# A change to a kernel

A Trainium2 kernel in raw Bass. Each change is traced through the code before it is run; then its result is given, and at the end why.

## The inputs

The reference program's inputs, by name, type and shape:

~~~text
x: float32 [32, 64, 128]
ctx_1024: float32 [32, 64, 128]
L0_xattn_Wq: float32 [128, 128]
L0_xattn_bq: float32 [128]
L0_xattn_Wk: float32 [128, 128]
L0_xattn_bk: float32 [128]
L0_xattn_Wv: float32 [128, 128]
L0_xattn_bv: float32 [128]
L0_xattn_Wo: float32 [128, 128]
L0_xattn_bo: float32 [128]
L0_ffn_w_gate: float32 [128, 8]
L0_ffn_w_g: float32 [8, 128, 176]
L0_ffn_w_u: float32 [8, 128, 176]
L0_ffn_w_d: float32 [8, 176, 128]
L1_xattn_Wq: float32 [128, 128]
L1_xattn_bq: float32 [128]
L1_xattn_Wk: float32 [128, 128]
L1_xattn_bk: float32 [128]
L1_xattn_Wv: float32 [128, 128]
L1_xattn_bv: float32 [128]
L1_xattn_Wo: float32 [128, 128]
L1_xattn_bo: float32 [128]
L1_ffn_gate_w: float32 [128, 8]
L1_ffn_W1: float32 [8, 128, 512]
L1_ffn_b1: float32 [8, 512]
L1_ffn_W2: float32 [8, 512, 128]
L1_ffn_b2: float32 [8, 128]
~~~

## The kernel

This version passes the check below. Parts that the changes do not touch are left out, as marked.

~~~python
import itertools
from contextlib import ExitStack
import numpy as np
import concourse.bass as bass
from concourse import mybir
F32 = mybir.dt.float32
F16 = mybir.dt.float16
BF16 = mybir.dt.bfloat16
U32 = mybir.dt.uint32
ALU = mybir.AluOpType
ACT = mybir.ActivationFunctionType
AX = mybir.AxisListType
# ... lines 13 to 15 left out
D = 128
HEADS = 16
HD = D // HEADS
# ... lines 19 to 23 left out
EXPERTS = 8
# ... lines 25 to 34 left out
WSCALE = 1024.0
ASCALE = 16.0
ROW = D + 4
SLOTS = 2048
ST = 256
MT = 23
LOADS = 4
OUTS = 8
# ... lines 43 to 49 stand in the diff
def build(nc, a, out):
    tokens = a["x"].shape[0] * a["x"].shape[1]
    TILES = tokens // P
    GROUPS = TILES // G
    GT = G * P
    with ExitStack() as ctx:
# ... lines 56 to 91 left out
        b2_rows = sb("b2_rows", [P, EXPERTS, D], F16)
# ... lines 93 to 111 left out
        wg, wu, wd = (w0_flat[:, 2 * HID0 * n:2 * HID0 * (n + 1)].rearrange("p (i f) -> p i f", i=2) for n in range(3))
# ... lines 113 to 121 left out
        b2_raw = q_T[0:33, :, :].rearrange("p i n -> p (i n)").bitcast(F32)[:, 0:EXPERTS * D].rearrange("p (e d) -> p e d", e=EXPERTS)
        b2_hi = q_T[0:33, 1, 0:EXPERTS * D].rearrange("p (e d) -> p e d", e=EXPERTS)
# ... lines 124 to 146 left out
        m_T = carve([2, P], BF16)
# ... lines 148 to 156 left out
        act_f = carve([4, GT], F32)
        gated = carve([4, GT], F32)
        hid = carve([4, 2, GT], F16)
        combT = carve([tokens], F16)
        fx = carve([GROUPS, G * P], F32)
        xTa = carve([2, tokens], F16)
# ... lines 163 to 171 left out
        comb = carve([TILES, EXPERTS], F32)
        comb_words = used[0]
        comb16 = carve([TILES, P], F16)
# ... lines 175 to 180 left out
        place = carve([TILES, 2], F32).bitcast(U32)
# ... lines 182 to 195 left out
                                            fx[:, 2:4, :].rearrange("p g (m h d) -> p (g m) h d", m=2, h=2)) for n in range(4)]
        ps = ctx.enter_context(nc.psum_tensor("ps", [P, 8, 512], F32))
        half_bank = [ps[:, b, :].bitcast(F16) for b in range(8)]
# ... lines 199 to 211 stand in the diff
        SUM = [F[1][f"sum{n}"] for n in range(GROUPS)]
        sorted_rows = nc.dram_tensor("sorted_rows", (EXPERTS * SLOTS + ST, ROW), U32).ap()
        expert_sums = nc.dram_tensor("expert_sums", (2 * SLOTS + MT * ST, D), F32).ap()
        w_in = [a["L0_ffn_w_g"].rearrange("e d m -> d e m"), a["L0_ffn_w_u"].rearrange("e d m -> d e m"),
                a["L0_ffn_w_d"].rearrange("e m d -> (e m) d").rearrange("(j p) d -> p j d", p=P)]
        w_out = [wg, wu, wd]
# ... lines 218 to 227 left out
        def alive(t):
            return not isinstance(t, int) or 0 <= t < TILES
        def part_chosen(t):
            return next((p for p, (t0, t1) in enumerate(SORT_PARTS) if t == t1 + 2), None)
# ... lines 232 to 324 left out
        def _(act):
# ... lines 326 to 328 left out
            def weights_high(l):
                act.wait_ge(s["wt_ps"], l + 1)
                nc.scalar.activation(wq32[:, l, :], ps[:, 6, 0:P], ACT.Copy, scale=ASCALE).then_inc(s["wt_hi"], 1)
                nc.scalar.activation(wo32[:, l, :], ps[:, 6, 3 * P:4 * P], ACT.Copy, scale=ASCALE).then_inc(s["wt_hi"], 1)
                nc.scalar.activation(wT[:, 0, 4 * l + 1:4 * l + 4, :], ps[:, 6, P:4 * P].rearrange("p (a b) -> p a b", a=3),
                                     ACT.Copy, scale=ASCALE).then_inc(s["wt_hi"], 1)
# ... lines 335 to 339 left out
            def values_high(l, j):
                act.wait_ge(KV["v_ps"], 2 * GROUPS * l + j + 1)
                for h2 in range(2):
                    hi, lo, f = value_parts(j, h2)
                    nc.scalar.activation(hi, f, ACT.Copy).then_inc(KV["v_hi"], 1)
            def turned_queries(l, g):
# ... lines 346 to 348 left out
                nc.scalar.activation(xT32[:, g % 2, :], ps[:, 6, :], ACT.Copy).then_inc(KV["xt"], 1)
# ... lines 350 to 354 left out
            def split_high(n):
                c, r = n // 2, slice(n % 2 * HID0 // 2, (n % 2 + 1) * HID0 // 2)
                act.wait_ge(s["ch0_in"], 16 * 3)
                nc.scalar.activation(w_out[c][:, 0, r], w_stage0[c][:, r], ACT.Copy, scale=WSCALE).then_inc(s["ch_hi"], 1)
            def attention(l):
                q = A
                def step(t):
# ... lines 362 to 364 left out
                        values_high(1, 7)
                    if alive(t + 1):
                        act.wait_ge(q["p_ps"], 2 * T + 3)
# ... lines 368 to 381 stand in the diff
                        nc.scalar.activation(oT[:, (t - 1) % 2, :], ps[:, 7, 0:P], ACT.Copy).then_inc(q["ot"], 1)
                    if l == 1 and alive(t - 3):
                        turned_rows(t - 3)
                    if alive(t + 2):
                        for h in range(2):
                            act.wait_ge(q["fold"], 2 * T + 5 + h)
                            positive_wait(act, q["p_ps"], 2 * T + 1 + h)
                            nc.scalar.activation(probs[:, t % 2, h * HALF:(h + 1) * HALF], ps[:, 2 * (t % 2) + h, :], ACT.Exp,
                                                 scale=float(HD) ** -0.5 / ASCALE ** 2).then_inc(q["ex"], 1)
                    if alive(t + 1):
                        positive_wait(act, q["p_lop"], T)
                        nc.scalar.activation(p_f[:, (t + 1) % 2, :], ps[:, 5, :], ACT.Copy).then_inc(q["p_f"], 1)
                    if l == 1 and alive(t - 2):
# ... lines 395 to 404 left out
            def rows_normalise(j):
                act.wait_ge(F[1]["nm"], j + 1)
                nc.scalar.activation(rows32[:, j, 0:D], x[:, j, :], ACT.Identity, bias=shift[:, j:j + 1], scale=rstd[:, j:j + 1]).then_inc(F[1]["xh"], 1)
            def turned_rows(j):
# ... lines 409 to 411 left out
                nc.scalar.activation(xT_now[:, j % 2, :], ps[:, 6, 3 * P:4 * P], ACT.Copy).then_inc(q["xt_hi"], 1)
            def routing_high(q, p):
                t0, t1 = PARTS[p]
                act.wait_ge(q["xt_ps"], p + 1)
                nc.scalar.activation(xTa[:, 0, t0 * P:t1 * P], ps[:, part_bank[p], 0:(t1 - t0) * P], ACT.Copy).then_inc(q["xt_hi"], 1)
            def sort_rows():
                q = F[1]
                for t in range(TILES + 1, TILES + 4):
                    if alive(t - 2):
                        rows_normalise(t - 2)
                    if alive(t - 3):
                        turned_rows(t - 3)
# ... lines 424 to 449 stand in the diff
                        nc.scalar.activation(w12[:, 0, c, :], w_stage[:, c % 2, :], ACT.Copy, scale=WSCALE).then_inc(s["ch_hi"], 1)
            def experts1():
                q = F[1]
                def slots_high(j):
                    act.wait_ge(q["slots_ps"], j + 1)
                    positive_wait(act, q["up"], 2 * j - 2)
                    nc.scalar.activation(xs_T[:, j % 2, 0, :], ps[:, 4 + j % 2, 0:ST], ACT.Copy).then_inc(q["xs_hi"], 1)
                def weigh(j):
                    act.wait_ge(q["down"], j + 1)
                    positive_wait(act, SO[j % OUTS], 32 * (j // OUTS))
                    nc.scalar.activation(ys[j % OUTS], ps[:, 6 + j % 2, 0:ST].rearrange("p (h d) -> p h d", h=2), ACT.Copy,
                                         scale=1 / WSCALE).then_inc(q["y"], 1)
                act.wait_ge(q["b1_ps"], 1)
                nc.scalar.activation(b1_now[:, :, :], ps[:, 3, 0:STEPS1 * MT].rearrange("p (f j) -> p f j", f=STEPS1), ACT.Copy).then_inc(q["b1"], 1)
                slots_high(0)
                slots_high(1)
                act.wait_ge(q["b1"], 1)
                for j in range(MT):
                    for u in range(2):
                        n = 2 * j + u
                        act.wait_ge(q["up"], n + 1)
                        positive_wait(act, q["lo"], n - 3)
                        for f in range(2):
                            nc.scalar.activation(act_f[:, n % 4, f * ST:(f + 1) * ST], ps[:, n % 4, f * ST:(f + 1) * ST], ACT.Gelu,
                                                 bias=b1_now[:, 2 * u + f, j:j + 1], scale=1 / WSCALE).then_inc(q["act"], 1)
# ... lines 475 to 486 left out
                for g in range(GROUPS):
                    act.wait_ge(SUM[g], 32)
                    for t in range(G * g, G * g + G):
                        nc.scalar.activation(sums[:, 1, t, :], sums[:, 1, t, :], ACT.Copy, scale=prob[:, t, 1:2]).then_inc(q["wq"], 1)
            weights_high(0)
            act.wait_ge(s["col_ps"], 1)
            nc.scalar.activation(cols[:, :], ps[:, 5, 0:P], ACT.Copy)
            nc.scalar.activation(bias16[:, :], ps[:, 5, N_B1:N_B1 + 6], ACT.Copy, scale=ASCALE).then_inc(s["cols"], 1)
            act.wait_ge(s["cols"], 1)
            act.wait_ge(s["zero"], 3)
            def context_high(g):
                act.wait_ge(s["ct_ps"], g + 1)
                nc.scalar.activation(ctx_T[:, 0, g * GT:(g + 1) * GT], ps[:, g % 2, :], ACT.Copy).then_inc(s["ct_hi"], 1)
# ... lines 500 to 530 left out
        def _(pool):
# ... lines 532 to 538 left out
            def rstds(t, width, n, slot=0):
# ... lines 540 to 543 left out
                nc.gpsimd.tensor_tensor(rstd[:, bass.ds(t, width)], mv[:, bass.ds(t, width), 1:2].rearrange("p a o -> p (a o)"),
                                        minus_half[:, 0:1].broadcast_to([P, width]), ALU.pow).then_inc(s["rs"], width)
            def row_normalise(l, t):
                pool.wait_ge(s["rs"], 2 * l * TILES + G * (t // G + 1))
                nc.gpsimd.tensor_scalar(fx[:, row_slot(l, t // G), (t % G) * P:(t % G + 1) * P], x[:, t, :], mv[:, t, 0:1], rstd[:, t:t + 1],
                                        ALU.subtract, ALU.mult).then_inc(KV["xh"], 1)
# ... lines 550 to 553 left out
            def attention(l):
                q = A
                def step(t):
                    T = TILES * l + t
                    if l == 1 and alive(t - 2):
                        j = t - 2
                        pool.wait_ge(s["ag"], j + 3 * TILES + 1)
                        nc.gpsimd.tensor_tensor(rstd[:, j:j + 1], mv[:, j, 1:2], minus_half[:, 0:1], ALU.pow).then_inc(s["rs"], 1)
                    if l == 0 and alive(t - 2):
                        j = t - 2
                        rstds(j, 1, j + TILES, j % 2)
                        if j < POOL_ROWS:
                            pool.wait_ge(s["rs"], j + (2 * l + 1) * TILES + 1)
                            nc.gpsimd.tensor_scalar(rows_now[j // G][:, j % G * P:(j % G + 1) * P], x[:, j, :], mv[:, j, 0:1], rstd[:, j:j + 1],
                                                    ALU.subtract, ALU.mult).then_inc(F[l]["xh"], 1)
                    if alive(t + 3):
                        v = (t + 3) % 2
                        pool.wait_ge(q["mx"], 2 * T + 8)
                        positive_wait(pool, q["mt_ps"], T + 2)
# ... lines 573 to 577 left out
                    if alive(t + 1):
# ... lines 579 to 588 left out
            def scatter(t):
                q = F[1]
                if t == 0:
                    pool.wait_ge(q["tok"], 1)
                pool.wait_ge(q["place"], next(p for p, (t0, t1) in enumerate(SORT_PARTS) if t0 <= t < t1) + 1)
                pool.wait_ge(q["xh"], t + 1)
                for c in range(2):
# ... lines 596 to 606 stand in the diff
            pool.wait_ge(s["zero"], 4)
            pool.wait_ge(s["ones"], 2)
            for g in range(GROUPS):
# ... lines 610 to 616 stand in the diff
                pool.wait_ge(q["hi"], n + 1)
                nc.gpsimd.tensor_tensor(hid[:, n % 4, 1, :], gated[:, n % 4, :], hid[:, n % 4, 0, :],
                                        ALU.subtract).then_inc(q["lo"], 1)
                g, k = divmod(n - 6, STEPS0)
# ... lines 621 to 633 left out
            for j in range(MT):
                pool.wait_ge(q["gate"], j + 1)
# ... lines 636 to 640 left out
        def _(dve):
# ... lines 642 to 654 left out
            def weights_low(l):
                dve.wait_ge(s["wt_hi"], 3 * l + 3)
                nc.vector.scalar_tensor_tensor(wT[:, 1, 4 * l + 1:4 * l + 4, :].rearrange("p a b -> p (a b)"), ps[:, 6, P:4 * P], ASCALE,
                                               wT[:, 0, 4 * l + 1:4 * l + 4, :].rearrange("p a b -> p (a b)"),
                                               ALU.mult, ALU.subtract).then_inc(s["wt_lo"], 1)
# ... lines 660 to 666 left out
            def output_bias():
                dve.wait_ge(s["bo_ps"], 1)
                for r in (0, 32):
                    nc.vector.scalar_tensor_tensor(bias_sum[r:r + 1, :, :], bias_raw[r:r + 1, :, :], ASCALE ** 2,
                                                   ps[r:r + 1, 6, 0:2 * P].rearrange("p (l d) -> p l d", l=2), ALU.mult, ALU.add).then_inc(s["bo"], 1)
# ... lines 672 to 713 left out
            def attention(l):
# ... lines 715 to 717 left out
                def statistics(t):
                    dve.wait_ge(q["res"], TILES * l + t + 1)
# ... lines 720 to 728 left out
                        nc.vector.tensor_scalar(mv[:, t, 1:2], mv_now[:, t % 2, 1:2], EPS, None, ALU.add).then_inc(s["ag"], 1)
                def row_shift(t):
                    dve.wait_ge(s["rs"], t + 3 * TILES + 1)
                    nc.vector.scalar_tensor_tensor(shift[:, t:t + 1], mv_now[:, t % 2, 0:1], -1.0, rstd[:, t:t + 1],
                                                   ALU.mult, ALU.mult).then_inc(F[1]["nm"], 1)
                def step(t):
# ... lines 735 to 743 left out
                    if alive(t - 1):
# ... lines 745 to 749 left out
                        for b in range(PER_TILE):
                            rows = slice(64 * b, 64 * b + 64)
                            nc.vector.tensor_tensor(
                                o_n[rows, u, :].rearrange("p (a h v) -> p a h v", h=2, v=HD), o[rows, :, b, :, 0:HD],
                                rden[rows, u, :].rearrange("p (a h o) -> p a h o", h=2, o=1).broadcast_to([64, PAIRS, 2, HD]),
                                ALU.mult).then_inc(q["on"], 1)
# ... lines 756 to 759 left out
                    if alive(t + 1):
                        dve.wait_ge(q["p_hi"], 2 * T + 3)
                        positive_wait(dve, q["o_ps"], T)
                        nc.vector.tensor_tensor(pT[:, (t + 1) % 2, 1, 0:4, :].rearrange("p a b -> p (a b)"), ps[:, 4, :],
                                                pT[:, (t + 1) % 2, 0, 0:4, :].rearrange("p a b -> p (a b)"), ALU.subtract).then_inc(q["p_lo"], 1)
                    if alive(t - 2):
# ... lines 766 to 774 stand in the diff
                        rank(F[l], 0)
                    if l == 0 and t == TILES:
                        rank(F[l], 2)
                    if alive(t + 3):
# ... lines 779 to 784 left out
                    if alive(t - 1):
                        dve.wait_ge(q["y_ps"], T)
                        nc.vector.scalar_tensor_tensor(x[:, t - 1, :], ps[:, 7, P:2 * P], inv, x[:, t - 1, :], ALU.mult, ALU.add).then_inc(q["res"], 1)
                    if l == 1 and alive(t - 2):
# ... lines 789 to 808 left out
            def choose(i):
                q = F[1]
                t0, t1 = SORT_PARTS[i]
                r, n = slice(t0, t1), t1 - t0
                c = 320 + EXPERTS * (t0 % 4)
                dve.wait_ge(q["lg_ps"], t1)
                nc.vector.tensor_copy(logits[:, r, :], ps[:, 7, c:c + n * EXPERTS].rearrange("p (t e) -> p t e", e=EXPERTS)).then_inc(q["lg"], 1)
                dve.wait_ge(q["lg"], i + 1)
                for t in range(t0, t1):
                    nc.vector.max(top_v[:, t, :], logits[:, t, :]).then_inc(q["top"], 1)
                for t in range(t0, t1):
                    dve.wait_ge(q["top"], t + 1)
                    nc.vector.max_index(top_i[:, t, :], top_v[:, t, :], logits[:, t, :]).then_inc(q["idx"], 1)
                dve.wait_ge(q["idx"], t1)
                nc.vector.tensor_copy(rows32[:, r, D:D + 2], top_i[:, r, 0:2]).then_inc(q["rk"], 1)
                dve.wait_ge(q["rk"], next(rank_steps))
                nc.vector.tensor_tensor(pick[:, r, :, :], iota8[:, :].unsqueeze(1).unsqueeze(1).broadcast_to([P, n, 2, EXPERTS]),
                                        rows32[:, r, D:D + 2].unsqueeze(3).broadcast_to([P, n, 2, EXPERTS]), ALU.is_equal).then_inc(q["rk"], 1)
                dve.wait_ge(q["rk"], next(rank_steps))
                nc.vector.tensor_tensor(chosen16[:, r, :], pick[:, r, 0, :], pick[:, r, 1, :], ALU.add).then_inc(q["a16"], 1)
            def locate(i):
                q = F[1]
                t0, t1 = SORT_PARTS[i]
# ... lines 832 to 834 left out
                nc.vector.tensor_tensor(ranked[:, 0:n, :], ps[:, 7, 352:352 + n * EXPERTS].rearrange("p (t e) -> p t e", e=EXPERTS),
                                        base.unsqueeze(1).broadcast_to([P, n, EXPERTS]), ALU.add).then_inc(q["rk"], 1)
                nc.vector.tensor_tensor(bases[:, (i + 1) % 2, :], ps[:, 7, 384:392], base, ALU.add).then_inc(q["bs"], 1)
                dve.wait_ge(q["rk"], next(rank_steps))
                nc.vector.tensor_tensor(picked[:, 0:n, :, :], pick[:, r, :, :], ranked[:, 0:n, :].unsqueeze(2).broadcast_to([P, n, 2, EXPERTS]),
                                        ALU.mult).then_inc(q["rk"], 1)
                dve.wait_ge(q["rk"], next(rank_steps))
                with nc.allow_low_precision(reason="row numbers, whole and below 2 ** 15"):
                    nc.vector.tensor_reduce(place[:, r, :], picked[:, 0:n, :, :], axis=AX.X, op=ALU.add).then_inc(q["place"], 1)
                dve.wait_ge(q["place"], i + 1)
                dve.wait_ge(q["bs"], i + 1)
            def sort_rows():
# ... lines 847 to 857 left out
                nc.vector.tensor_tensor(prob[:, :, 1], prob[:, :, 1], prob[:, :, 0], ALU.mult).then_inc(q["pr"], 1)
            def tile_table(q):
                over_e = lambda ap: ap.unsqueeze(1).broadcast_to([P, MT, EXPERTS])
                over_t = lambda ap: ap.unsqueeze(2).broadcast_to([P, MT, EXPERTS])
                nc.vector.tensor_tensor(counts, bases[:, len(SORT_PARTS) % 2, :], first_row, ALU.subtract).then_inc(q["rk"], 1)
                dve.wait_ge(q["rk"], next(rank_steps))
                nc.vector.tensor_tensor(spans, counts.unsqueeze(2).broadcast_to([P, EXPERTS, 8]),
                                        multiples.unsqueeze(1).broadcast_to([P, EXPERTS, 8]), ALU.is_gt).then_inc(q["rk"], 1)
                dve.wait_ge(q["rk"], next(rank_steps))
                nc.vector.tensor_reduce(tiles_of, spans, axis=AX.X, op=ALU.add).then_inc(q["rk"], 1)
                dve.wait_ge(q["rk"], next(rank_steps))
                nc.vector.tensor_tensor(spans, upto, tiles_of.unsqueeze(1).broadcast_to([P, EXPERTS, EXPERTS]), ALU.mult).then_inc(q["rk"], 1)
                dve.wait_ge(q["rk"], next(rank_steps))
                nc.vector.tensor_reduce(ends, spans, axis=AX.X, op=ALU.add).then_inc(q["rk"], 1)
                dve.wait_ge(q["rk"], next(rank_steps))
                nc.vector.tensor_tensor(passed, over_t(tile_id), over_e(ends), ALU.is_ge).then_inc(q["rk"], 1)
                dve.wait_ge(q["rk"], next(rank_steps))
                nc.vector.tensor_reduce(tile_e, passed, axis=AX.X, op=ALU.add).then_inc(q["rk"], 1)
                dve.wait_ge(q["rk"], next(rank_steps))
                nc.vector.tensor_scalar(expert_i, tile_e, EXPERTS - 1.0, None, ALU.min).then_inc(q["tbl"], 1)
                nc.vector.tensor_tensor(weighed, passed, over_e(tiles_of), ALU.mult).then_inc(q["rk"], 1)
                dve.wait_ge(q["rk"], next(rank_steps))
                nc.vector.tensor_reduce(tile_n, weighed, axis=AX.X, op=ALU.add).then_inc(q["rk"], 1)
                dve.wait_ge(q["rk"], next(rank_steps))
                nc.vector.scalar_tensor_tensor(tile_n, tile_n, -float(ST), tile_first, ALU.mult, ALU.add).then_inc(q["rk"], 1)
                dve.wait_ge(q["rk"], next(rank_steps))
                nc.vector.scalar_tensor_tensor(tile_row, tile_e, float(SLOTS), tile_n, ALU.mult, ALU.add).then_inc(q["rk"], 1)
                dve.wait_ge(q["rk"], next(rank_steps))
                nc.vector.tensor_scalar(row_i, tile_row, float(EXPERTS * SLOTS), None, ALU.min).then_inc(q["tbl"], 1)
                nc.vector.tensor_scalar(own_e, tile_e, EXPERTS - 1.0, lane, ALU.min, ALU.is_equal).then_inc(q["tbl"], 1)
            def chunk0_low(n):
                c, r = n // 2, slice(n % 2 * HID0 // 2, (n % 2 + 1) * HID0 // 2)
                dve.wait_ge(s["ch_hi"], n + 1)
                nc.vector.scalar_tensor_tensor(w_out[c][:, 1, r], w_stage0[c][:, r], WSCALE, w_out[c][:, 0, r],
# ... lines 892 to 898 stand in the diff
                rank(q, 3)
                rank(q, 4)
                dve.wait_ge(q["top"], TILES)
# ... lines 902 to 906 left out
                for c in range(2):
                    nc.vector.tensor_tensor(one_hot[:, c, :, :], iota8[:, :].unsqueeze(1).broadcast_to([P, TILES, EXPERTS]),
                                            top_f[:, :, c:c + 1].broadcast_to([P, TILES, EXPERTS]), ALU.is_equal).then_inc(q["oh"], 1)
# ... lines 910 to 914 left out
                nc.vector.tensor_tensor(prob[:, :, 1], prob[:, :, 1], prob[:, :, 0], ALU.mult).then_inc(q["pr"], 1)
                dve.wait_ge(q["pr"], 4)
                dve.wait_ge(q["oh"], 2)
                for c in range(2):
                    nc.vector.tensor_tensor(one_hot[:, c, :, :], one_hot[:, c, :, :],
                                            prob[:, :, c:c + 1].broadcast_to([P, TILES, EXPERTS]), ALU.mult).then_inc(q["oh"], 1)
# ... lines 921 to 933 stand in the diff
                                        ALU.subtract, ALU.mult).then_inc(F[l]["xd"], 1)
            def rank(q, p):
                t0, t1 = PARTS[p]
                dve.wait_ge(q["lg_ps"], p + 1)
                nc.vector.tensor_scalar(logits[:, t0:t1, :], ps[:, part_bank[p], 0:(t1 - t0) * EXPERTS].rearrange("p (t e) -> p t e", e=EXPERTS),
                                        1 / WSCALE, None, ALU.mult).then_inc(q["lg"], 1)
                dve.wait_ge(q["lg"], p + 1)
                for t in range(t0, t1):
                    nc.vector.max(top_v[:, t, :], logits[:, t, :]).then_inc(q["top"], 1)
                for t in range(t0, t1):
                    dve.wait_ge(q["top"], t + 1)
                    nc.vector.max_index(top_i[:, t, :], top_v[:, t, :], logits[:, t, :]).then_inc(q["idx"], 1)
            def low(q, p):
                t0, t1 = PARTS[p]
                dve.wait_ge(q["xt_hi"], p + 1)
                nc.vector.tensor_tensor(xTa[:, 1, t0 * P:t1 * P], ps[:, part_bank[p], 0:(t1 - t0) * P], xTa[:, 0, t0 * P:t1 * P],
                                        ALU.subtract).then_inc(q["xt_lo"], 1)
            def experts0():
# ... lines 952 to 962 stand in the diff
                            c = 4 * ((n - h) // K0) + CHUNK_STEPS.index((n - h) % K0)
                            dve.wait_ge(s["ch_hi"], PIECES + c + 1)
                            r = slice(h * M1, (h + 1) * M1)
                            nc.vector.scalar_tensor_tensor(w12[:, 1, c, r], w_stage[:, c % 2, r], WSCALE, w12[:, 0, c, r],
                                                           ALU.mult, ALU.subtract).then_inc(s["ch_lo"], 1)
                    if n > STEPS0 and (n - 4) % STEPS0 == 0:
                        residual0(n // STEPS0 - 1)
            def residual0(g):
                q = F[0]
                dve.wait_ge(q["down"], STEPS0 * (g + 1))
                nc.vector.scalar_tensor_tensor(
                    x[:, G * g:G * g + G, :].rearrange("p t d -> p (t d)"), ps[:, 6 + g % 2, :], 1 / WSCALE,
                    x[:, G * g:G * g + G, :].rearrange("p t d -> p (t d)"), ALU.mult, ALU.add).then_inc(q["res"], 1)
                n = 2 * TILES + G * g
                dve.wait_ge(q["res"], g + 2)
# ... lines 978 to 984 left out
            def experts1():
                q = F[1]
                def arrive(j):
                    m = j % LOADS
                    dve.wait_ge(q["xs_hi"], j + 1)
                    nc.vector.tensor_tensor(xs_T[:, j % 2, 1, :], ps[:, 4 + j % 2, 0:ST], xs_T[:, j % 2, 0, :], ALU.subtract).then_inc(q["xs_lo"], 1)
                    dve.wait_ge(LD[m], 16 * (j // LOADS + 1))
                    nc.vector.tensor_scalar(own[:, j % 2, :], slots32[:, m, :, D], tile_e[:, j:j + 1], -float(SLOTS), ALU.is_equal, ALU.mult).then_inc(q["rk"], 1)
                    dve.wait_ge(q["rk"], next(rank_steps))
                    nc.vector.tensor_tensor(to_now[:, j % 2, :], own[:, j % 2, :], slots32[:, m, :, D + 2], ALU.add).then_inc(q["rk"], 1)
                    dve.wait_ge(q["rk"], next(rank_steps))
                    nc.vector.tensor_tensor(to_row[:, j, :], to_now[:, j % 2, :], spare_row[:, j, :], ALU.min).then_inc(q["gate"], 1)
                dve.wait_ge(q["tbl"], 3)
                arrive(0)
                arrive(1)
                for j in range(MT):
                    for u in range(2):
# ... lines 1002 to 1004 left out
                        nc.vector.tensor_copy(hid1[:, n % 8, 0, :], act_f[:, n % 4, :]).then_inc(q["hi"], 1)
                        dve.wait_ge(q["hi"], n + 1)
                        nc.vector.tensor_tensor(hid1[:, n % 8, 1, :], act_f[:, n % 4, :], hid1[:, n % 8, 0, :], ALU.subtract).then_inc(q["lo"], 1)
# ... lines 1008 to 1010 left out
                for g in range(GROUPS):
                    dve.wait_ge(SUM[g], 32)
                    for t in range(G * g, G * g + G):
                        nc.vector.scalar_tensor_tensor(x[:, t, :], sums[:, 0, t, :], prob[:, t, 0:1], x[:, t, :], ALU.mult, ALU.add).then_inc(q["add"], 1)
# ... lines 1015 to 1060 left out
        def _(pe):
            def three(dst, lhs, rhs, start=True, stop=True, **kw):
                pe.matmul(dst, lhs[0], rhs[0], start=start, stop=False, **kw)
                pe.matmul(dst, lhs[0], rhs[1], start=False, stop=False, **kw)
                return pe.matmul(dst, lhs[1], rhs[0], start=False, stop=stop, **kw)
# ... lines 1066 to 1225 left out
            def sort_step(t):
                q = F[1]
                i = part_ranked(t)
                if i is not None:
                    pe.wait_ge(q["a16"], i + 1)
                    t0, t1 = SORT_PARTS[i]
                    for j in range(t0, t1):
# ... lines 1233 to 1236 left out
                    for j in range(t0, t1):
                        mm = pe.matmul(ps[:, 7, 384:392], every16[:, :], chosen16[:, j, :], start=(j == t0), stop=(j == t1 - 1))
                    mm.then_inc(q["rk_ps"], 1)
                if alive(t - 3):
# ... lines 1241 to 1244 left out
            def sort_rows():
                for t in range(TILES + 1, TILES + 4):
                    bank7_read(t)
                    if alive(t - 3):
# ... lines 1249 to 1251 left out
            def turn_part(l, p):
                q = F[l]
                t0, t1 = PARTS[p]
# ... lines 1255 to 1260 left out
                for t in range(t0, t1):
                    if t < POOL_ROWS:
                        pe.wait_ge(q["xh"], t + 1)
                    else:
                        pe.wait_ge(q["xd"], t - POOL_ROWS + 1)
                    mm = pe.transpose(ps[:, part_bank[p], (t - t0) * P:(t - t0 + 1) * P], rows_now[t // G][:, t % G * P:(t % G + 1) * P], ident[:, :])
                mm.then_inc(q["xt_ps"], 1)
            def part_logits(l, p):
                q = F[l]
                t0, t1 = PARTS[p]
                pe.wait_ge(s["small_lo"], 1)
                pe.wait_ge(q["xt_lo"], p + 1)
                for t in range(t0, t1):
                    r = slice(t * P, (t + 1) * P)
                    mm = three(ps[:, part_bank[p], (t - t0) * EXPERTS:(t - t0 + 1) * EXPERTS], (xTa[:, 0, r], xTa[:, 1, r]),
                               (gate_w[:, l, 0, :], gate_w[:, l, 1, :]))
                mm.then_inc(q["lg_ps"], 1)
            def routing(l):
                q = F[l]
                turn_part(l, 3)
                turn_part(l, 4)
                part_logits(l, 3)
                part_logits(l, 4)
                pe.wait_ge(q["lg"], 4)
# ... lines 1285 to 1291 stand in the diff
                    if t % 8 == 7:
                        mm.then_inc(q["ct_ps"], 1)
            def down(dst, h, w, first, last):
                for t in range(G):
                    r = slice(t * P, (t + 1) * P)
                    mm = three(dst[:, r], (h[:, 0, r], h[:, 1, r]), w, start=first and t == 0, stop=last, skip_group_check=True)
# ... lines 1298 to 1301 left out
                tok = slice(1024 * i + GT * (k // STEPS0), 1024 * i + GT * (k // STEPS0) + GT)
                return i, k, f, tok
            def gate_up(n):
                i, k, f, tok = place0(n)
# ... lines 1306 to 1312 stand in the diff
                for n in range(N0 + LAG0):
                    if n < N0:
                        _, k, f, tok = place0(n)
                        if n >= 2:
                            gate_up(n)
                        if n == K0:
                            pe.wait_ge(q["ct_a"], 1)
                        positive_wait(pe, q["gt"], n - 1)
                        pe.matmul(ps[:, 4 + k % 2, :], expert_rows[:, f], combT[:, tok], start=True, stop=True).then_inc(q["up"], 1)
                    elif n > N0:
                        project_keys(1, n - N0 - 1)
                    if n >= LAG0:
# ... lines 1325 to 1327 left out
                        if f == 0 and g >= 2:
                            pe.wait_ge(q["res"], g)
                        down(ps[:, 6 + g % 2, :], hid[:, j % 4, :, :],
                             (wd[:, 0, f * P:(f + 1) * P], wd[:, 1, f * P:(f + 1) * P]), f == 0, f == STEPS0 - 1).then_inc(q["down"], 1)
            def experts1():
                q = F[1]
                def turn(j):
                    pe.wait_ge(LD[j % LOADS], 16 * (j // LOADS + 1))
                    positive_wait(pe, q["xs_lo"], j - 1)
                    for h in range(2):
                        mm = pe.transpose(ps[:, 4 + j % 2, h * P:(h + 1) * P], slots32[:, j % LOADS, h, 0:D], ident[:, :])
                    mm.then_inc(q["slots_ps"], 1)
                def up(j, e):
                    pe.wait_ge(q["xs_lo"], j + 1)
                    for u in range(2):
                        n = 2 * j + u
                        positive_wait(pe, q["act"], 2 * (n - 3))
                        for f2 in range(2):
                            f = 2 * u + f2
                            fs = slice(f * P, (f + 1) * P)
                            mm = three(ps[:, n % 4, f2 * ST:(f2 + 1) * ST], (w1[:, 0, e, fs], w1[:, 1, e, fs]),
                                       (xs_T[:, j % 2, 0, :], xs_T[:, j % 2, 1, :]))
                        mm.then_inc(q["up"], 1)
                def down(j, e):
                    positive_wait(pe, q["y"], j - 1)
                    dst = [ps[:, 6 + j % 2, h * P:(h + 1) * P] for h in range(2)]
                    for h in range(2):
                        pe.matmul(dst[h], two_rows[:, :], b2_rows[:, e, :], start=(h == 0), stop=False, skip_group_check=True)
                    for f in range(STEPS1):
# ... lines 1357 to 1360 left out
                        for h in range(2):
                            r = slice((2 * (f % 2) + h) * P, (2 * (f % 2) + h + 1) * P)
                            mm = three(dst[h], (hid1[:, n % 8, 0, r], hid1[:, n % 8, 1, r]), w,
                                       start=False, stop=(f == STEPS1 - 1), skip_group_check=True)
                    mm.then_inc(q["down"], 1)
                pe.wait_ge(q["tbl"], 1)
# ... lines 1367 to 1422 left out
    two = np.zeros((P, P), np.float16)
    two[[0, 32]] = 1
# ... lines 1425 to 1437 left out
    earlier = (lane < np.arange(P)[None, :]).astype(np.float16)
# ... lines 1439 to 1455 left out
~~~

## The check

Each version is built for the chip and then run in the instruction-level simulator with its race detector on. The run must end, and the outputs must be finite and agree with the reference within bounds. A version can fail by a data race, a semaphore race, a deadlock, NaN or inf, wrong values, a read of memory that it has not written, or a refusal by the build. The simulator fills memory that was never written with NaN and refuses most reads of bytes that still belong to an earlier tile. The race detector takes semaphore waits and drains, with what follows from them, as order. Queue order serves between TensorE's matmuls and transposes, except in the row-tile case below; on another engine it does not order a compute instruction's write after an earlier compute instruction's read, whatever the distance. It also counts as data races, when nothing orders them, two engines on one PSUM bank and 32-partition quadrant, reads included; two matmuls from different row tiles of one tiling mode into one bank and quadrant; and two Pool instructions in which different Q7 cores both read or both write the same 16 partitions, the cores being counted from each operand's start partition. A wait on an engine's compute instruction covers its earlier compute instructions. Most reads of SBUF or PSUM bytes last written under another tensor's name are refused, padding included.

## Change 1, to the kernel above

~~~diff
--- before.py
+++ after.py
@@ -43,7 +43,7 @@
 FILLS = 16
 SORT_PARTS = ((0, 4), (4, 8), (8, 10), (10, 12), (12, 14), (14, 15), (15, 16))
 TABLE = 192
-HI_ROW, LO_ROW, HI2_ROW = 0, 32, 64
+HI_ROW, LO_ROW = 0, 32
 def positive_wait(eng, sem, value):
     if not isinstance(value, int) or value > 0:
         eng.wait_ge(sem, value)
@@ -199,13 +199,13 @@
         m_bank = ps[:, 7, 2 * P:2 * P + P // 2].bitcast(BF16)
         PARTS = ((0, 4), (4, 8), (8, 12), (12, 15), (15, 16))
         part_bank = (0, 1, 2, 3, 5)
-        POOL_ROWS = 12
+        POOL_ROWS = 15
         s = sems("ld_x0 ld_x1 ld_x2 ld_x3 ld_c0 ld_c1 ld_c2 ld_c3 ld_w0 ld_w1 ld_k ld_s col_ps cols ids ones wt_ps wt_hi wt_lo ct_ps ct_hi ct_lo "
                  "small_hi small_lo zero st agg ag rs out_d ch0_in ch_in0 ch_in1 ch_hi ch_lo init bv bo_ps bo b2")
         KV = sems("k_ps k_hi k_lo v_ps v_hi v_lo kd0 kd1 xh xt_ps xt q_ps q_hi q_lo", "_kv")
         A = sems("s_half s_ps mx mh ml mt_ps mt fold ex p_ps p_hi p_f p_lo p_lop o_ps rd on ot_ps ot y_ps res", "_a")
         F = [sems("xh xt_ps xt_hi lg_ps lg top idx ex pr up act hi lo down "
-                  + ("xd xt_lo oh cb c16 ct_ps ct_a ct_d res t1 gt", "a16 rk_ps rk bs place tbl b1_ps b1 slots_ps xs_hi xs_lo gate y "
+                  + ("gu xd xt_lo oh cb c16 ct_ps ct_a ct_d res t1 gt", "a16 rk_ps rk bs place tbl b1_ps b1 slots_ps xs_hi xs_lo gate y "
                      "tok nm wq sc ld0 ld1 ld2 ld3 so0 so1 so2 so3 so4 so5 so6 so7 sum0 sum1 sum2 sum3 add")[l], f"_f{l}") for l in range(2)]
         LD = [F[1][f"ld{n}"] for n in range(LOADS)]
         SO = [F[1][f"so{n}"] for n in range(OUTS)]
@@ -368,14 +368,14 @@
                         positive_wait(act, q["o_ps"], T)
                         nc.scalar.activation(pT[:, (t + 1) % 2, 0, 0:4, :], ps[:, 4, :].rearrange("p (a b) -> p a b", a=4),
                                              ACT.Copy).then_inc(q["p_hi"], 1)
+                    if alive(t + 2):
+                        act.wait_ge(q["mt_ps"], T + 3)
+                        positive_wait(act, q["fold"], 2 * T + 2)
+                        nc.scalar.activation(m_T[:, t % 2, :], m_bank, ACT.Copy).then_inc(q["mt"], 1)
                     if alive(t + 1):
                         act.wait_ge(q["p_ps"], 2 * T + 4)
                         nc.scalar.activation(pT[:, (t + 1) % 2, 0, 4:8, :], ps[:, 5, :].rearrange("p (a b) -> p a b", a=4),
                                              ACT.Copy).then_inc(q["p_hi"], 1)
-                    if alive(t + 2):
-                        act.wait_ge(q["mt_ps"], T + 3)
-                        positive_wait(act, q["fold"], 2 * T + 2)
-                        nc.scalar.activation(m_T[:, t % 2, :], m_bank, ACT.Copy).then_inc(q["mt"], 1)
                     if alive(t - 1):
                         act.wait_ge(q["ot_ps"], T)
                         positive_wait(act, q["y_ps"], T - 2)
@@ -424,26 +424,34 @@
                 act.wait_ge(q["pr"], 1)
                 nc.scalar.activation(prob[:, :, 1], diff, ACT.Exp).then_inc(q["ex"], 1)
                 nc.scalar.activation(act_warm[:, 1:2], minus_half[:, :], ACT.Gelu)
+            def output_bias_rows():
+                act.wait_ge(s["b2"], 32)
+                nc.scalar.activation(b2_rows[0:1, :, :], b2_raw[0:1, :, :], ACT.Copy, scale=WSCALE)
+                nc.scalar.activation(b2_hi[32:33, :, :], b2_raw[32:33, :, :], ACT.Copy, scale=WSCALE).then_inc(s["b2"], 1)
+                act.wait_ge(s["b2"], 33)
+                nc.scalar.activation(b2_raw[32:33, :, :], b2_raw[32:33, :, :], ACT.Copy, scale=WSCALE).then_inc(s["b2"], 1)
             def routing(l):
                 q = F[l]
+                output_bias_rows()
                 routing_high(q, 3)
                 routing_high(q, 4)
                 act.wait_ge(q["pr"], 1)
                 nc.scalar.activation(prob[:, :, 1], diff, ACT.Exp).then_inc(q["ex"], 1)
                 nc.scalar.activation(act_warm[:, l:l + 1], minus_half[:, :], ACT.Silu)
-                act.wait_ge(q["ct_ps"], 2)
-                nc.scalar.activation(combT[:, tokens // 2:tokens], half_bank[7], ACT.Copy).then_inc(q["ct_a"], 1)
             def experts0():
                 q = F[0]
                 for n in range(N0 + 1):
                     if n < N0:
-                        act.wait_ge(q["up"], n + 1)
+                        act.wait_ge(q["gu"], n + 1)
                         positive_wait(act, q["gt"], n - 3)
                         nc.scalar.activation(act_f[:, n % 4, :], ps[:, n % 2, :], ACT.Silu, scale=1 / WSCALE).then_inc(q["act"], 1)
                     if n >= 1:
                         act.wait_ge(q["gt"], n)
                         positive_wait(act, q["down"], n - 4)
                         nc.scalar.activation(hid[:, (n - 1) % 4, 0, :], gated[:, (n - 1) % 4, :], ACT.Copy).then_inc(q["hi"], 1)
+                    if n == 3:
+                        act.wait_ge(q["ct_ps"], 2)
+                        nc.scalar.activation(combT[:, tokens // 2:tokens], half_bank[7], ACT.Copy).then_inc(q["ct_a"], 1)
                     if n % K0 in CHUNK_STEPS:
                         c = 4 * (n // K0) + CHUNK_STEPS.index(n % K0)
                         act.wait_ge((s["ch_in0"], s["ch_in1"])[c % 2], 16 * (c // 2 + 1))
@@ -596,11 +604,7 @@
                     nc.gpsimd.indirect_dma_start(out=sorted_rows, out_offset=bass.IndirectOffsetOnAxis(ap=place[:, t, c:c + 1], axis=0),
                                                  in_=rows32[:, t, :].bitcast(U32), in_offset=None).then_inc(q["sc"], 16)
             def output_bias_rows():
-                pool.wait_ge(s["b2"], 32)
-                nc.gpsimd.tensor_scalar(b2_rows[0:1, :, :], b2_raw[0:1, :, :], WSCALE, None, ALU.mult)
-                nc.gpsimd.tensor_scalar(b2_hi[32:33, :, :], b2_raw[32:33, :, :], WSCALE, None, ALU.mult).then_inc(s["b2"], 1)
-                pool.wait_ge(s["b2"], 33)
-                nc.gpsimd.tensor_scalar(b2_raw[32:33, :, :], b2_raw[32:33, :, :], WSCALE, None, ALU.mult).then_inc(s["b2"], 1)
+                pool.wait_ge(s["rs"], 2 * TILES)
                 pool.wait_ge(s["b2"], 34)
                 nc.gpsimd.tensor_tensor(b2_rows[32:33, :, :], b2_raw[32:33, :, :], b2_hi[32:33, :, :], ALU.subtract).then_inc(s["b2"], 1)
                 pool.wait_ge(s["b2"], 35)
@@ -610,7 +614,6 @@
                 rstds(G * g, G, G * g, g % 2 * G)
                 queries_normalise(g)
             attention(0)
-            pool.wait_ge(s["rs"], 2 * TILES)
             output_bias_rows()
             q = F[0]
             for n in range(N0):
@@ -766,9 +769,6 @@
                         statistics(t - 2)
                     if l == 0 and t == TILES - 2:
                         low(F[l], 0)
-                    if l == 0 and t == TILES:
-                        normalise(l, TILES - 4)
-                        normalise(l, TILES - 3)
                     if l == 0 and t == TILES - 2:
                         low(F[l], 1)
                     if l == 0 and t == TILES - 1:
@@ -892,7 +892,6 @@
                                                ALU.mult, ALU.subtract).then_inc(s["ch_lo"], 1)
             def routing(l):
                 q = F[l]
-                normalise(l, TILES - 2)
                 normalise(l, TILES - 1)
                 low(q, 3)
                 low(q, 4)
@@ -921,13 +920,18 @@
                 dve.wait_ge(q["oh"], 4)
                 nc.vector.tensor_tensor(comb, one_hot[:, 0, :, :], one_hot[:, 1, :, :], ALU.add).then_inc(q["cb"], 1)
                 dve.wait_ge(q["cb"], 1)
-                for col in (HI_ROW, HI2_ROW):
-                    nc.vector.tensor_copy(comb16[:, :, col:col + EXPERTS], comb).then_inc(q["c16"], 1)
-                dve.wait_ge(q["c16"], 2)
+                nc.vector.tensor_copy(comb16[:, :, HI_ROW:HI_ROW + EXPERTS], comb).then_inc(q["c16"], 1)
+                dve.wait_ge(q["c16"], 1)
                 nc.vector.tensor_tensor(comb16[:, :, LO_ROW:LO_ROW + EXPERTS], comb, comb16[:, :, HI_ROW:HI_ROW + EXPERTS],
                                         ALU.subtract).then_inc(q["c16"], 1)
+                activated(0)
                 dve.wait_ge(q["ct_ps"], 1)
                 nc.vector.tensor_copy(combT[:, 0:tokens // 2], half_bank[6]).then_inc(q["ct_d"], 1)
+            def activated(n):
+                q = F[0]
+                dve.wait_ge(q["act"], n + 1)
+                nc.vector.scalar_tensor_tensor(act_f[:, n % 4, :], ps[:, 2 + n % 2, :], 1 / WSCALE, act_f[:, n % 4, :],
+                                               ALU.mult, ALU.mult).then_inc(q["t1"], 1)
             def normalise(l, t):
                 dve.wait_ge(s["rs"], t + (1 + (2 * l + 1) * TILES))
                 nc.vector.tensor_scalar(rows_now[t // G][:, t % G * P:(t % G + 1) * P], x[:, t, :], mv[:, t, 0:1], rstd[:, t:t + 1],
@@ -952,11 +956,11 @@
                 q = F[0]
                 nc.vector.memset(wait_carrier[:, :], 0.0).then_inc(q["res"], 1)
                 for n in range(N0):
-                    dve.wait_ge(q["act"], n + 1)
-                    nc.vector.scalar_tensor_tensor(act_f[:, n % 4, :], ps[:, 2 + n % 2, :], 1 / WSCALE, act_f[:, n % 4, :],
-                                                   ALU.mult, ALU.mult).then_inc(q["t1"], 1)
+                    if n > 0:
+                        activated(n)
                     dve.wait_ge(q["t1"], n + 1)
                     positive_wait(dve, q["lo"], n - 3)
+                    dve.wait_ge(q["up"], n + 1)
                     nc.vector.tensor_tensor(gated[:, n % 4, :], ps[:, 4 + n % 2, :], act_f[:, n % 4, :], ALU.mult).then_inc(q["gt"], 1)
                     for h in range(2):
                         if (n - h) % K0 in CHUNK_STEPS:
@@ -1285,7 +1289,7 @@
                 pe.wait_ge(s["ch_lo"], PIECES)
                 gate_up(0)
                 gate_up(1)
-                pe.wait_ge(q["c16"], 3)
+                pe.wait_ge(q["c16"], 2)
                 for t in range(TILES):
                     c = (t % 8) * P
                     mm = pe.transpose(half_bank[6 + t // 8][:, c:c + P], comb16[:, t, :], ident16[:, :])
@@ -1306,7 +1310,7 @@
                 xs = (xTa[:, 0, tok], xTa[:, 1, tok])
                 positive_wait(pe, F[0]["gt"], n - 1)
                 three(ps[:, k % 2, :], (wg[:, 0, f], wg[:, 1, f]), xs)
-                three(ps[:, 2 + k % 2, :], (wu[:, 0, f], wu[:, 1, f]), xs)
+                three(ps[:, 2 + k % 2, :], (wu[:, 0, f], wu[:, 1, f]), xs).then_inc(F[0]["gu"], 1)
             def experts0():
                 q = F[0]
                 pe.wait_ge(q["ct_d"], 1)
~~~

### Trace

1. The hunks, in order.
- `HI2_ROW` is dropped.
- `POOL_ROWS` goes from 12 to 15, and a semaphore `gu` is added to `F[0]`.
- ACT attention: the `m_bank` read (bank 7) moves ahead of the second `p_hi` copy (bank 5).
- ACT gains `output_bias_rows` (`b2_raw`, `b2_hi`, `b2_rows`, `s["b2"]`) at the head of `routing`.
- The `half_bank[7]` copy moves into `experts0` at n == 3, and Silu waits on `gu`, not `up`.
- Pool keeps only the subtract, and its `rs` wait moves inside the function.
- DVE loses `normalise` for tiles 12, 13 and 14.
- DVE writes one copy into `comb16` instead of two, gains `activated(0)` in `routing`, and gains an `up` wait before `gated`.
- PE waits for `c16` at 2, and `gate_up` increments `gu`.

2. Normalise counts. `PARTS` ends at 16, so TILES = 16. Pool normalises j < 15, and `xh` reaches 15. `turn_part` waits `xh >= t+1` for t = 0..14. For t = 15 it waits `xd >= 15-15+1 = 1`, and DVE now issues exactly one `normalise(l, 15)`. Each new Pool row follows `pool.wait_ge(s["rs"], j + TILES + 1)`, the same event the DVE version waited on: t + 1 + TILES for l = 0. The counts agree.

3. `c16` and `comb16`. One copy gives 1, DVE waits for 1, the subtract gives 2, and PE waits for 2. Columns 64:72 of `comb16` are no longer written here, yet `pe.transpose(..., comb16[:, t, :], ...)` reads all 128 columns. Columns 8:32, 40:64 and 72:128 were never written by these lines either, so a fill exists elsewhere. Whether it covers 64:72, and whether `expert_rows` weights row 64, lies in lines left out. The host constants are unchanged. If row 64 carried weight, the old sum was hi + lo + hi, which is not a plain split, so zero weight fits better. This stays unproven.

4. `output_bias_rows` on ACT. `act.wait_ge(s["b2"], 32)` covers two DMAs. The increments then run 33 (ACT), 34 (ACT), 35 (Pool), as before.
- The in-place scale of partition 32 follows `act.wait_ge(s["b2"], 33)`, which covers the earlier read of it.
- `b2_rows[0:1]` has no increment of its own, but a wait on the later ACT instruction covers it.
- The operands are SBUF, start at partitions 0 and 32, and convert fp32 to fp16, which is legal for an activation Copy.
- `b2_hi` is `q_T[.., 1, ..]`, written after ACT's own `attention(0)`. The lines ordering the DMA into `q_T`, and any prior zeroing of `b2_rows`, are left out.

5. ACT reorder in attention. The block carries its waits, `mt_ps >= T+3` and `fold >= 2T+2`. Does the bank 7 read now meet a DVE or PE access to bank 7? It moved earlier, by one instruction, and stays behind `mt_ps`. A PE write that waited on `p_hi >= 2T+4` now also covers it. A cycle would need PE's `mt_ps` T+3 to depend on the second `p_hi` of this step, and PE's attention lines are left out. No fault shows in the printed lines.

6. The `gu` count. `gate_up(0)` and `gate_up(1)` run in `routing`, giving 1 and 2, and `gate_up(n)` gives n+1 after that. ACT's Silu n waits `gu >= n+1`. The increment sits on the last matmul, and the Trainium skill, "TensorE: Matmul & The Clock Gate", states that matmuls complete in program order. Bank n%2 is therefore complete. Bank n%2 is rewritten by `gate_up(n+2)` behind `gt >= n+1`, which follows `t1` n+1 and `act` n+1, so the write waits for the read.

7. `activated(0)` in DVE `routing`. It waits `act >= 1`, which needs `gu >= 1`, the end of ACT's `routing` and `pr >= 1`. All of these precede it. PE's `gate_up(0)` needs `lg >= 4` and `ch_lo >= PIECES`, as it did before `c16`. DVE issues the `c16` increments before `activated(0)`, so no cycle forms.
- It reads bank 2. `part_bank[2] = 2` was last read by `rank(.., 2)`, earlier on DVE and followed by waits on `lg`.
- ACT's last read of bank 2 precedes Silu 0, which `act >= 1` covers.
- ACT's Silu 1 reads bank 1, after `gt >= -2` is skipped. DVE's `rank(.., 1)` on bank 1 is covered through PE's `lg >= 4` and then `gu`.

8. Silu 0 now starts without `up`, so before `ct_d`. It writes `act_f[:, 0, :]`. The earlier wait on `up` implied `ct_d`, and so the whole DVE `routing` and PE's transposes. Could `act_f` alias routing buffers such as `comb`, `one_hot` or `logits`? The printed carve lines run `act_f`, `gated`, `hid`, `combT`, `fx`, `xTa` in sequence, and `comb` comes some lines later, with lines 163 to 171 left out. A reset of `used` there cannot be excluded or shown. What is printed gives these buffers separate carves.

9. `gated` on DVE. It reads bank 4 + n%2 after the new `dve.wait_ge(q["up"], n + 1)`, which replaces the order once carried through ACT. For n = 0, `up` 1 follows PE's `ct_d >= 1`, which DVE raised in `routing`. The write to `gated` slot n%4 waits `lo >= n-3`, and Pool's `lo` follows `hi`. The check closes on that wait.

10. The moved `half_bank[7]` copy. At ACT n = 3 it waits `ct_ps >= 2`, long since raised. PE waits `ct_a >= 1` only at n == K0. ACT reaching n = 3 needs `gu >= 4` and `gt >= 3`, that is PE at n = 3, so no cycle forms if K0 > 3.

Who writes bank 7 next? The `down` for g = 1 writes `ps[:, 6 + g % 2, :]` at PE n = STEPS0 + LAG0. `place0` has `tok = 1024*i + GT*(k // STEPS0)` with GT = 512, so K0 = 2·STEPS0. That `down` can come before n == K0, so `ct_a` may not cover it. In the old code ACT's later `hi` increments covered it, since the copy preceded all of them.

`down` j consumes `hid` slot j, and needs `lo >= j+1`, hence `hi >= j+1`, which ACT raises at its n = j+1. The copy sits after the `hi` write of n = 3 (`hi` = 3). So `hi >= 4` covers it, which holds for j ≥ 3, and bank 7 is first written at j = STEPS0. `HID0` and STEPS0 are left out, as is PE's wait at lines 1325 to 1327. The `divmod(n - 6, STEPS0)` and `(n - 4) % STEPS0` lines and eight experts suggest STEPS0 well above 3. With STEPS0 ≥ 3 the order holds. No DVE access to bank 7 occurs before `residual0(1)`.

11. Weighing. No printed line yields a certain fault. The riskiest new access is ACT's late read of `half_bank[7]` against `down` of g = 1. It is closed by the `hi` increment at ACT n = 4, through Pool's `pool.wait_ge(q["hi"], n + 1)`, provided STEPS0 ≥ 3. Behind it rank the early `act_f` write, columns 64:72 of `comb16` and the attention reorder, each depending on omitted lines. A pass is the likelier result, with a data race the main alternative.

Verdict before the run: it passes the check (chance of passing: 66 in 100).

### Result

The version passed the check. It also gave the right result on a Trainium2 chip.

## Why change 1 passed

A near version failed with a data race:

~~~text
RaceCondition: Serialization hazard (Pool instruction with Q7 core 2 reading SBUF partitions 32-47 then Pool instruction with Q7 core 0 reading SBUF partitions 32-47): the earlier instruction is Pool instruction #131 and engine Pool is only synchronized with Pool instructions through #130 when the current instruction issues; two Q7 cores both reading, or both writing, the same 16 SBUF partitions at the same time can corrupt data and hang the Pool engine (seen on trn2 hardware). Make the Pool engine wait for the earlier instruction's completion before it issues the current one.
Earlier instruction:
[cut]
~~~

From that version to this one (the hunks that bear on the fault; 6 others are left out):

~~~diff
--- before.py
+++ after.py
@@ -604,4 +605,5 @@
                                                  in_=rows32[:, t, :].bitcast(U32), in_offset=None).then_inc(q["sc"], 16)
             def output_bias_rows():
+                pool.wait_ge(s["rs"], 2 * TILES)
                 pool.wait_ge(s["b2"], 34)
                 nc.gpsimd.tensor_tensor(b2_rows[32:33, :, :], b2_raw[32:33, :, :], b2_hi[32:33, :, :], ALU.subtract).then_inc(s["b2"], 1)
~~~

The easiest place to break was Pool's `output_bias_rows`. With the three scalings moved to ACT, its first instruction is the subtract into `b2_rows[32:33, :, :]`, whose operands start at partition 32.

The rule comes from the check and the message. Cores are counted from each operand's start partition, so core 0 reads partitions 32-47 here, while in a 128-partition Pool instruction core 2 reads them. Both reading unordered is a race.

`pool.wait_ge(s["rs"], 2 * TILES)` closes it. The 32nd `rs` increment is the `rstds` of tile 15 (16 + 16), which Pool issues after the `tensor_scalar` of tile 14. The original kernel had this wait before the call; the change moved it inside.

The near version lacks it and holds only `pool.wait_ge(s["b2"], 34)`, now met by ACT. Its message has Pool synchronized through #130, not #131. That is likely the last `rstds` against the subtract, since the message is cut before the pair is named.

The Trainium skill, "GPSIMD Engine Reference", says consecutive Pool instructions are no barrier between cores. The near version on a chip: not run.

The trace in hindsight. One detail is false and does not bear on the result: step 4 says the ACT scalings convert fp32 to fp16, but the third writes `b2_raw` in place, fp32 to fp32. The pass was reached without testing the line that decides it. Step 1 lists the move of the `rs` wait, and step 4 counts `b2` to 35, but no step checks the partition-32 subtract against earlier Pool instructions. Step 11 ranked the late `half_bank[7]` read as riskiest instead.

Steps 3, 4, 5, 8 and 10 rested on left-out lines, and step 10 guessed STEPS0 ≥ 3. The simulator run settles the race doubts of steps 5, 8 and 10 for the checker. Correct values in the simulator and on the chip settle step 3's doubt over columns 64:72 of `comb16` for these inputs.

To carry over. When work is moved off Pool and a remaining Pool instruction starts at a partition other than 0, check that a wait or an explicit drain still orders it after Pool's own earlier instructions in which a different Q7 core reads, or writes, the same 16 partitions. A wait now met by another engine does not order the Q7 cores unless that engine had waited for Pool's instruction, directly or through other engines' waits.
